# A change to a kernel

A Trainium2 kernel in raw Bass. Each change is traced through the code before it is run; then its result is given, and at the end why.

## The inputs

From the reference program:

~~~python
kernel_name = 'mk_xattn_ffn_d1_seqx_r2_e5b600'
~~~

The reference program's inputs, by name, type and shape:

~~~text
x: float32 [16, 224, 512]
ctx_768: float32 [16, 750, 384]
mask_BxS2_bk0: bool [16, 750]
L0_xattn_W_q: float32 [512, 512]
L0_xattn_W_k: float32 [384, 512]
L0_xattn_W_v: float32 [384, 512]
L0_xattn_W_o: float32 [512, 512]
L0_xattn_b_o: float32 [512]
L0_ffn_Wr: float32 [512, 8]
L0_ffn_W1: float32 [8, 512, 2048]
L0_ffn_W2: float32 [8, 2048, 512]
~~~

## The kernel

This version passes the check below. Parts that the changes do not touch are left out, as marked.

~~~python
from contextlib import ExitStack
import concourse.bass as bass
from concourse import mybir
F32 = mybir.dt.float32
F32R = mybir.dt.float32r
I32 = mybir.dt.int32
U32 = mybir.dt.uint32
U8 = mybir.dt.uint8
ALU = mybir.AluOpType
ACT = mybir.ActivationFunctionType
AX = mybir.AxisListType
B, S, D = 16, 224, 512
SK, DC = 750, 384
H, DH = 8, 64
E, F = 8, 2048
NTOK = B * S
CAP = 1120
R = 112
NT = NTOK // R
KC = 125
NKEY = 2 * KC
DCH, CCH = D // 128, DC // 128
# ... lines 23 to 28 left out
CAPT = (CAP + 127) // 128
BLK = 3
NBLK = CAPT // BLK
FCH = F // 128
ZCOLS = 128
NDUMP = CAPT * 128
def f32(ap):
    return ap.bitcast(F32)
def wait_unless_first(engine, sem, value):
    if not isinstance(value, int) or value > 0:
        engine.wait_ge(sem, value)
def held(engine, passed, sem, value):
    engine.wait_ge(sem, value)
    engine.sem_inc(passed, 1)
def preamble(nc, T, A):
    with ExitStack() as ctx:
# ... lines 45 to 47 left out
        sem = lambda n: ctx.enter_context(nc.semaphore(n))
        b_in, mask_in, cleared, ident_done = sem("b_in"), sem("mask_in"), sem("cleared"), sem("ident_done")
# ... lines 50 to 52 left out
        def _(sp):
# ... lines 54 to 59 left out
        def _(pool):
# ... lines 61 to 68 left out
        def _(dve):
# ... lines 70 to 82 left out
        def _(pe):
# ... lines 84 to 140 left out
def attention_short(nc, T, A):
    with ExitStack() as ctx:
        def sb(name, shape, dt=F32):
            return ctx.enter_context(nc.sbuf_tensor(name, shape, dt))
        def psum(name):
            return ctx.enter_context(nc.psum_tensor(name, [128, 512], F32))
        def sem(name):
            return ctx.enter_context(nc.semaphore(name))
# ... lines 149 to 151 left out
        xn2 = sb("xn2", [R, TP, D])
        xT = [sb(f"xT_{k}", [128, DCH, TP * R], F32R) for k in ("hi", "lo")]
        cT = [sb(f"cT_{k}", [128, CCH, TP * KC], F32R) for k in ("hi", "lo")]
        qz = [[sb(f"q{h}_{k}", [128, 2, TP * R], F32R) for k in ("hi", "lo")] for h in range(2)]
        kT = [sb(f"k_{k}", [128, 2, TP * KC], F32R) for k in ("hi", "lo")]
        v_sb = [sb(f"v_{k}", [KC, TP, HP, 192], F32R) for k in ("hi", "lo")]
        P = sb("probs", [R, 4, 2, NKEY])
        pT = [sb(f"pT_{k}", [KC, 2, 2 * S], F32R) for k in ("hi", "lo")]
        oT = [sb(f"oT_{k}", [128, HP, TP * R], F32R) for k in ("hi", "lo")]
# ... lines 161 to 180 left out
        passed = sem("passed")
# ... lines 182 to 202 left out
        def _(sp):
# ... lines 204 to 232 left out
        def _(pool):
# ... lines 234 to 240 left out
            def iteration(p, nxt):
# ... lines 242 to 244 left out
                for u in range(NU):
# ... lines 246 to 248 left out
                    nc.gpsimd.tensor_tensor(P[:, u % 4], P[:, u % 4], rsum[:, u % 4, :].unsqueeze(2).to_broadcast([R, 2, NKEY]),
                                            ALU.mult).then_inc(normed, 1)
# ... lines 251 to 263 left out
        def _(act):
            def split_hi(p, nxt, kind, i):
                act.wait_ge(proj_mm, ring(p, nxt, kind, i) + 1)
                src = bank(p, nxt, kind, i)
                if kind == "fx":
                    nc.scalar.activation(xT[0][:, i, :], src[:, 0:TP * R], ACT.Copy).then_inc(proj_hi, 1)
                elif kind == "fc":
                    nc.scalar.activation(cT[0][:, i, :], src[:, 0:TP * KC], ACT.Copy).then_inc(proj_hi, 1)
                elif kind == "v":
                    nc.scalar.activation(v_sb[0][:, i, :, 0:64], v_half(src, 0), ACT.Copy)
                    nc.scalar.activation(v_sb[0][:, i, :, 128:192], v_half(src, 1), ACT.Copy).then_inc(proj_hi, 1)
                elif kind == "q":
                    nc.scalar.activation(qz[0][0][0:64, i % 2, :], src[0:64, 0:TP * R], ACT.Copy)
                    nc.scalar.activation(qz[1][0][64:128, i % 2, :], src[64:128, 0:TP * R], ACT.Copy).then_inc(proj_hi, 1)
                else:
                    nc.scalar.activation(kT[0][:, i % 2, :], src[:, 0:TP * KC], ACT.Copy).then_inc(proj_hi, 1)
            def iteration(p, nxt):
                for kind, i in split_steps(nxt):
# ... lines 282 to 290 left out
                    elif kind == "t":
                        act.wait_ge(t_mm, NU * p + i + 1)
                        nc.scalar.activation(pT[0][:, i % 2, :], psT[i % 2][0:KC, 0:2 * S], ACT.Copy).then_inc(pt_hi, 1)
                    elif kind == "o" and i % 2:
                        j, hp, b = i // 2, i // 4, (i // 2) % 2
                        act.wait_ge(o_mm, NU // 2 * p + j + 1)
                        nc.scalar.activation(oT[0][:, hp, b * S:(b + 1) * S], psO[j % 2][:, 0:S], ACT.Copy).then_inc(o_hi, 1)
            def split_weight(name):
                at, n = PARTS[name]
                for c in range(at, at + n):
                    act.wait_ge(w_in[c % NS], 16 * (c // NS + 1))
                    nc.scalar.activation(T["w_hi"][:, c, :], ring_slots[c % NS], ACT.Copy).then_inc(w_hi, 1)
# ... lines 303 to 314 left out
        def _(dve):
            def split_lo(p, nxt, kind, i):
# ... lines 317 to 330 left out
                nc.vector.tensor_tensor(o, a, f32(h), ALU.subtract).then_inc(proj_done, 1)
# ... lines 332 to 349 left out
            def mask_bias(n):
                dve.wait_ge(m_in, 32 * n)
                nc.vector.tensor_scalar(mb[:], m_sb[:], 1.0, BIG, ALU.subtract, ALU.mult).then_inc(mbias, 1)
                dve.wait_ge(mbias, n)
            def tail_stats(p, nxt, t):
# ... lines 355 to 357 left out
                nc.vector.tensor_tensor(xr[:, t, :], bank(p, nxt, "wo", t)[0:R, :], xr[:, t, :], ALU.add).then_inc(proj_done, 1)
# ... lines 359 to 362 left out
            def tail_apply(p, t):
                dve.wait_ge(rs2_done, TP * p + t + 1)
                nc.vector.tensor_scalar(xn2[:, t, :], xr[:, t, :], mv2[:, t, 0:1], rs2[:, t:t + 1],
                                        ALU.subtract, ALU.mult).then_inc(xn2_done, 1)
            def iteration(p, nxt):
                for kind, i in steps(nxt):
# ... lines 369 to 388 left out
                    elif kind == "t":
                        dve.wait_ge(pt_hi, NU * p + i + 1)
                        nc.vector.tensor_tensor(pT[1][:, i % 2, :], psT[i % 2][0:KC, 0:2 * S], f32(pT[0][:, i % 2, :]),
                                                ALU.subtract).then_inc(pt_lo, 1)
                    elif kind == "o" and i % 2:
                        j, hp, b = i // 2, i // 4, (i // 2) % 2
                        dve.wait_ge(o_hi, NU // 2 * p + j + 1)
                        nc.vector.tensor_tensor(oT[1][:, hp, b * S:(b + 1) * S], psO[j % 2][:, 0:S],
                                                f32(oT[0][:, hp, b * S:(b + 1) * S]), ALU.subtract).then_inc(o_lo, 1)
# ... lines 398 to 423 left out
            def split_weight(name):
                at, n = PARTS[name]
                for c in range(at, at + n):
                    dve.wait_ge(w_hi, c + 1)
                    nc.vector.tensor_tensor(T["w_lo"][:, c, :], ring_slots[c % NS], f32(T["w_hi"][:, c, :]),
                                            ALU.subtract).then_inc(w_lo, 1)
# ... lines 430 to 439 left out
        def _(pe):
            ident = T["ident"]
            def product(out, stationary, moving, n, first=True, last=True):
                for c in range(n):
                    for j, (a, b) in enumerate(((0, 0), (0, 1), (1, 0))):
                        mm = nc.tensor.matmul(out, stationary(a, c), moving(b, c), start=first and c == 0 and j == 0,
                                              stop=last and c == n - 1 and j == 2, skip_group_check=True)
                return mm
# ... lines 448 to 547 left out
        for it in range(2):
            out += [("s", h, it), ("pT", h, it), ("o", h, it)]
    for it in range(2):
        out += [("oT", 0, it), ("wo", 0, it), ("x2T", 0, it), ("lg", 0, it)]
    return out
def attention_general(nc, T, A):
    with ExitStack() as ctx:
        def sb(name, shape, dt=F32):
            return ctx.enter_context(nc.sbuf_tensor(f"g_{name}", shape, dt))
        def sem(name):
            return ctx.enter_context(nc.semaphore(f"g_{name}"))
        NK, HALF = SK // KC, SK // 2
# ... lines 560 to 562 left out
        x_sb, xr, xn2, c_sb = sb("x", [R, 2, D]), sb("xr", [R, 2, D]), sb("xn2", [R, 2, D]), sb("c", [KC, NK, DC])
        m_sb, mb, P = sb("m", [R, SK], U8), sb("mask_bias", [R, SK]), sb("probs", [R, SK])
        xT, cT = sb("xT", [128, DCH, 2 * R]), sb("cT", [128, CCH, SK])
# ... lines 566 to 573 left out
        passed = sem("passed")
# ... lines 575 to 580 left out
        def _(sp):
# ... lines 582 to 586 left out
            with sp.Fori(0, B) as b:
# ... lines 588 to 593 left out
                sp.dma_start(m_sb[:], A["mask"][bass.ds(b, 1), :].partition_broadcast(R)).then_inc(m_in, 16)
# ... lines 595 to 597 left out
                sp.dma_start(rows(A["xn2"]), xn2[:]).then_inc(xn2_out, 16)
# ... lines 599 to 601 left out
        def _(pool):
            def rstd(n, cols, v, r):
                pool.wait_ge(var, n)
                nc.gpsimd.tensor_tensor(r, v, T["eps"][0:R, 0:cols], ALU.add).then_inc(eps, 1)
                pool.wait_ge(eps, n)
                nc.gpsimd.tensor_tensor(r, r, T["mhalf"][0:R, 0:cols], ALU.pow).then_inc(rs_done, 1)
# ... lines 608 to 612 left out
        def _(act):
# ... lines 614 to 618 left out
        def _(dve):
            dve.sem_inc(taken, 1)
            with dve.Fori(0, B) as b:
                done = [0]
                def then(ins):
                    done[0] += 1
                    ins.then_inc(step, 1)
                    held(dve, passed, step, GSTEPS * b + done[0])
# ... lines 627 to 634 left out
                for it in range(2):
                    nc.vector.tensor_scalar(x_sb[:, it, :], x_sb[:, it, :], mv[:, it, 0:1], rs[:, it:it + 1],
                                            ALU.subtract, ALU.mult).then_inc(xn_done, 1)
# ... lines 638 to 640 left out
                for n, (kind, i, it) in enumerate(ORDER):
# ... lines 642 to 676 left out
                    elif kind == "wo":
                        nc.vector.tensor_tensor(xr[:, it, :], ps[0][0:R, :], xr[:, it, :], ALU.add).then_inc(x2_done, 1)
# ... lines 679 to 682 left out
                        nc.vector.tensor_scalar(xn2[:, it, :], xr[:, it, :], mv[:, it, 0:1], rs[:, it:it + 1],
                                                ALU.subtract, ALU.mult).then_inc(xn2_done, 1)
# ... lines 685 to 693 left out
        def _(pe):
            ident = T["ident"]
            def product(out, stationary, moving, n):
                for c in range(n):
                    mm = nc.tensor.matmul(out, stationary(c), moving(c), start=c == 0, stop=c == n - 1)
                return mm
            pe.wait_ge(w_in, 64)
            with pe.Fori(0, B) as b:
                for n, (kind, i, it) in enumerate(ORDER):
                    pe.wait_ge(taken, 1 + TAKEN * b + sum(k != "wo" for k, _, _ in ORDER[:n]))
# ... lines 704 to 726 left out
                            mm = nc.tensor.matmul(ps[k][0:R, 0:HALF], qT[:, mine], kT[:, k * HALF:(k + 1) * HALF], start=True, stop=True)
                    elif kind == "pT":
                        for j in range(NK):
                            at = j % (NK // 2) * R
                            mm = nc.tensor.transpose(ps[j // (NK // 2)][0:KC, at:at + R], P[:, j * KC:(j + 1) * KC], ident[0:R, 0:R])
                    elif kind == "o":
                        mm = product(ps[0][0:R, 0:DH], lambda c: pT[:, c, :], lambda c: v_sb[:, c, i * DH:(i + 1) * DH], NK)
                    elif kind in ("oT", "x2T"):
                        src = o_sb if kind == "oT" else xn2
                        for c in range(DCH):
                            mm = nc.tensor.transpose(ps[0][:, c * R:(c + 1) * R], src[:, it, c * 128:(c + 1) * 128], ident[0:R, 0:R])
                    elif kind == "wo":
                        mm = product(ps[0][0:R, :], lambda c: oT[:, c, :], lambda c: wo[:, c, :], DCH)
                    else:
                        mm = product(ps[0][0:R, 0:E], lambda c: x2T[:, c, :], lambda c: T["wr"][:, c, :], DCH)
                    mm.then_inc(made, 1)
def over_experts(ap):
    return ap.rearrange("p e t -> p t e")
def each_expert(ap):
    return ap.unsqueeze(1).to_broadcast([R, E, NT])
def each_token(ap):
# ... lines 748 to 757 stand in the diff
BEFORE = 5
def piece(T, k, pair, j):
    if j < 2:
        return T["w1"][k][:, 2 * j:2 * j + 2, pair * 256:(pair + 1) * 256]
    return T["w2"][k][:, 2 * pair + j - 2, :]
def staged(T, pair, j):
    s = T["stage"][:, pair % 2, j, :]
    return s.rearrange("p (c f) -> p c f", c=2) if j < 2 else s
def load_pair(sp, T, A, e, pair):
    w = A["w1"][bass.ds(e, 1)].rearrange("o (c p) f -> p (o c) f", p=128)
    sp.dma_start(T["stage"][:, pair % 2, 0:2, :].rearrange("p j (c f) -> p (j c) f", c=2),
                 w[:, :, pair * 256:(pair + 1) * 256]).then_inc(T["w_in"][pair % 2], 16)
    w = A["w2"][bass.ds(e, 1)].rearrange("o (c p) n -> p (o c) n", p=128)
    sp.dma_start(T["stage"][:, pair % 2, 2:4, :], w[:, 2 * pair:2 * pair + 2, :]).then_inc(T["w_in"][pair % 2], 16)
def split_pair_hi(act, nc, T, e, pair, j):
    act.wait_ge(T["w_in"][pair % 2], 32 * (WPAIRS // 2 * e + pair // 2 + 1))
    nc.scalar.activation(piece(T, 0, pair, j), staged(T, pair, j), ACT.Copy).then_inc(T["w_hi_done"], 1)
def split_pair_lo(engine, T, e, pair, j):
    engine.wait_ge(T["w_hi_done"], PIECES * (WPAIRS * e + pair) + j + 1)
    engine.tensor_tensor(piece(T, 1, pair, j), staged(T, pair, j), f32(piece(T, 0, pair, j)), ALU.subtract).then_inc(T["w_lo_done"], 1)
def router(nc, T, A):
    with ExitStack() as ctx:
        def sb(name, shape, dt=F32):
            return ctx.enter_context(nc.sbuf_tensor(name, shape, dt))
        def sem(name):
            return ctx.enter_context(nc.semaphore(name))
# ... lines 784 to 786 left out
        iota_i, iota_t, dump_i = sb("iota_i", [R, 128], I32), sb("iota_t_i", [R, CAPT], I32), sb("dump_i", [128, CAPT], I32)
        red, cnt, over = sb("red", [R, 4, NT]), sb("cnt", [R, E]), sb("over", [1, 2])
        more = sb("more_f", [1, E, NBLK])
# ... lines 790 to 794 left out
        def _(sp):
            for pair in range(EARLY):
                load_pair(sp, T, A, 0, pair)
            sp.wait_ge(T["dump_cleared"], 16 * CAPT)
        @block.gpsimd
        def _(pool):
            nc.gpsimd.iota(rank_i[:], pattern=[[-1, E], [0, NT]], base=E, channel_multiplier=0).then_inc(iotas, 1)
            nc.gpsimd.iota(id_i[:], pattern=[[R, NT]], base=0, channel_multiplier=1).then_inc(iotas, 1)
            nc.gpsimd.iota(iota_i[:], pattern=[[1, 128]], base=0, channel_multiplier=0).then_inc(iotas, 1)
            nc.gpsimd.iota(iota_t[:], pattern=[[1, CAPT]], base=0, channel_multiplier=0).then_inc(iotas, 1)
            nc.gpsimd.iota(dump_i[:], pattern=[[128, CAPT]], base=NTOK, channel_multiplier=1).then_inc(iotas, 1)
            nc.gpsimd.memset(T["ones_m"][:], 1.0).then_inc(consts, 1)
            nc.gpsimd.memset(T["after"][:], 1.0).then_inc(consts, 1)
            nc.gpsimd.memset(T["not_first"][:], 1.0).then_inc(consts, 1)
# ... lines 809 to 811 left out
            nc.gpsimd.memset(T["not_first"][:, :, 0:1], 0.0).then_inc(consts, 1)
# ... lines 813 to 816 left out
        def _(dve):
            done = [0]
            def then(ins):
                done[0] += 1
                ins.then_inc(step, 1)
                dve.wait_ge(step, done[0])
# ... lines 823 to 825 left out
            nc.vector.tensor_copy(T["iota"][:], iota_i[:])
            nc.vector.tensor_copy(T["iota_t"][:], iota_t[:])
            nc.vector.tensor_copy(T["dump"][:], dump_i[:])
            nc.vector.tensor_copy(T["vals"][:, :, :, 0], each_expert(id_i[:]))
            nc.vector.memset(T["vals"][:, :, :, 3], 1.0)
            then(nc.vector.tensor_reduce(red[:, 0, :], over_experts(logits[:]), AX.X, ALU.max))
            nc.vector.tensor_tensor(z[:], logits[:], each_expert(red[:, 0, :]), ALU.subtract).then_inc(shifted, 1)
# ... lines 833 to 847 left out
            then(nc.vector.tensor_tensor(T["has"][:], sel[:, 0], sel[:, 1], ALU.add))
            then(nc.vector.tensor_tensor(T["gate"][:], probs[:], T["has"][:], ALU.mult))
            nc.vector.tensor_copy(T["gate_hi"][:], T["gate"][:])
            nc.vector.tensor_copy(T["keep"][:], T["has"][:])
            then(nc.vector.tensor_reduce(cnt[:], T["has"][:], AX.X, ALU.add))
            nc.vector.tensor_copy(T["vals"][:, :, :, 1], f32(T["gate_hi"][:]))
            nc.vector.tensor_tensor(T["vals"][:, :, :, 2], T["gate"][:], f32(T["gate_hi"][:]), ALU.subtract)
# ... lines 855 to 859 left out
            nc.vector.tensor_copy(T["more"][:], more[:].rearrange("p e k -> p (e k)"))
# ... lines 861 to 863 left out
        def _(act):
# ... lines 865 to 870 left out
        def _(pe):
# ... lines 872 to 874 left out
def threshold(nc, T):
    with ExitStack() as ctx:
        def sb(name, shape, dt=F32):
            return ctx.enter_context(nc.sbuf_tensor(name, shape, dt))
        def sem(name):
            return ctx.enter_context(nc.semaphore(name))
        low, cand, bit, add_i = sb("low", [R, E], I32), sb("cand", [R, E], I32), sb("bit", [R, E], I32), sb("add_i", [R, E], I32)
        take, cnt, quota = sb("take", [R, E]), sb("tcnt", [R, E]), sb("quota", [R, E])
        ge, above, tie, before = sb("ge", [R, E, NT]), sb("above", [R, E, NT]), sb("tie", [R, E, NT]), sb("before_t", [R, E, NT])
# ... lines 884 to 889 left out
        def _(dve):
            def then(ins, at):
                ins.then_inc(step, 1)
                dve.wait_ge(step, at)
            then(nc.vector.memset(low[:], 0), 1)
            then(nc.vector.memset(bit[:], 1 << (BITS - 1)), 2)
            with dve.Fori(0, BITS) as i:
                at = SETUP + PER * i
                then(nc.vector.tensor_tensor(cand[:], low[:], bit[:], ALU.bitwise_or), at + 1)
                then(nc.vector.tensor_tensor(ge[:], T["gate"][:], each_token(cand[:].bitcast(F32)), ALU.is_ge), at + 2)
                then(nc.vector.tensor_tensor(ge[:], ge[:], T["has"][:], ALU.mult), at + 3)
                nc.vector.tensor_reduce(cnt[:], ge[:], AX.X, ALU.add).then_inc(part, 1)
# ... lines 902 to 908 left out
            then(nc.vector.tensor_tensor(above[:], T["gate"][:], least, ALU.is_gt), n + 1)
            then(nc.vector.tensor_tensor(above[:], above[:], T["has"][:], ALU.mult), n + 2)
            then(nc.vector.tensor_tensor(tie[:], T["gate"][:], least, ALU.is_equal), n + 3)
            then(nc.vector.tensor_tensor(tie[:], tie[:], T["has"][:], ALU.mult), n + 4)
            nc.vector.tensor_reduce(cnt[:], above[:], AX.X, ALU.add).then_inc(part, 1)
            dve.wait_ge(counted, BITS + 1)
            then(nc.vector.tensor_scalar(quota[:], ps[0:R, 0:E], -1.0, float(CAP), ALU.mult, ALU.add), n + 5)
            then(nc.vector.tensor_tensor_scan(flat(before[:]), flat(T["not_first"][:]), flat(tie[:]), 0.0, ALU.mult, ALU.add), n + 6)
            nc.vector.tensor_tensor(before[:], before[:], tie[:], ALU.subtract).then_inc(part, 1)
            dve.wait_ge(ranked, 1)
            then(nc.vector.tensor_tensor(ge[:], ps[0:R, 0:E * NT].rearrange("p (e t) -> p e t", e=E), each_token(quota[:]), ALU.is_lt), n + 7)
            then(nc.vector.tensor_tensor(tie[:], tie[:], ge[:], ALU.mult), n + 8)
            then(nc.vector.tensor_tensor(T["keep"][:], above[:], tie[:], ALU.add), n + 9)
        @block.tensor
        def _(pe):
            with pe.Fori(0, BITS + 1) as i:
                pe.wait_ge(part, i + 1)
                nc.tensor.matmul(ps[0:R, 0:E], T["ones_m"][:], cnt[:], start=True, stop=True).then_inc(counted, 1)
            pe.wait_ge(part, BITS + 2)
            nc.tensor.matmul(ps[0:R, 0:E * NT], T["after"][:], flat(tie[:]), start=True, stop=False)
            nc.tensor.matmul(ps[0:R, 0:E * NT], T["ones_m"][:], flat(before[:]), start=False, stop=True).then_inc(ranked, 1)
        @block.gpsimd
        def _(pool):
            pool.wait_ge(step, SETUP + PER * BITS + 9)
        @block.scalar
        def _(act):
            act.wait_ge(step, SETUP + PER * BITS + 9)
        @block.sync
# ... lines 937 to 942 stand in the diff
    with ExitStack() as ctx:
        def sb(name, shape, dt=F32):
            return ctx.enter_context(nc.sbuf_tensor(name, shape, dt))
        def psum(name):
            return ctx.enter_context(nc.psum_tensor(name, [128, 512], F32))
# ... lines 948 to 1127 stand in the diff
            nc.vector.tensor_tensor(before[:], before[:], T["keep"][:], ALU.subtract).then_inc(marks, 1)
            for bank in (*psH, psY[BLK - 1]):
                s = nc.vector.memset(bank[:], 0.0)
            s.then_inc(cleared, 1)
            dve.wait_ge(placed, 1)
            pos = psI[0:R, 0:E * NT].rearrange("p (e t) -> p e t", e=E)
            nc.vector.tensor_copy(pos_i[:, 0], pos).then_inc(prep, 1)
            dve.wait_ge(prep, 2)
            nc.vector.tensor_scalar(pos_i[:, 1], pos_i[:, 0], 7, None, ALU.logical_shift_right).then_inc(prep, 1)
            dve.wait_ge(prep, 3)
            nc.vector.tensor_copy(T["slot_tile"][:], pos_i[:, 1])
            nc.vector.tensor_scalar(pos_i[:, 0], pos_i[:, 0], 127, None, ALU.bitwise_and).then_inc(prep, 1)
            dve.wait_ge(prep, 4)
            nc.vector.tensor_copy(before[:], pos_i[:, 0]).then_inc(prep, 1)
            dve.wait_ge(prep, 5)
            nc.vector.scalar_tensor_tensor(out=flat(before[:]), in0=flat(before[:]), scalar=1.0, in1=flat(T["keep"][:]),
                                           op0=ALU.add, op1=ALU.mult).then_inc(prep, 1)
# ... lines 1145 to 1163 stand in the diff
                for c in chunks:
                    for j, (a, b) in enumerate(((0, 0), (0, 1), (1, 0))):
# ... lines 1166 to 1175 stand in the diff
                    m = tile_rows(k, t)
# ... lines 1177 to 1245 stand in the diff
        "ident": sb("ident", [128, 128]), "ones": sb("ones", [128, 1]), "mhalf": sb("mhalf", [128, TP]), "eps": sb("eps", [128, TP]),
        "minus_one": sb("minus_one", [128, 2]),
        "flag": sb("flag", [1, 1], I32), "logits": sb("logits", [R, E, NT]),
# ... lines 1249 to 1258 stand in the diff
    }
def expert_weights(nc, T, ctx):
    T["w1"] = [ctx.enter_context(nc.sbuf_tensor(f"w1_{k}", [128, DCH, F], F32R)) for k in ("hi", "lo")]
    T["w2"] = [ctx.enter_context(nc.sbuf_tensor(f"w2_{k}", [128, FCH, D], F32R)) for k in ("hi", "lo")]
    T["stage"] = ctx.enter_context(nc.sbuf_tensor("stage", [128, 2, PIECES, 512], F32))
    T["w_in"] = [ctx.enter_context(nc.semaphore(f"w_in{i}")) for i in range(2)]
    T["w_hi_done"], T["w_lo_done"] = (ctx.enter_context(nc.semaphore(f"w_split_{k}")) for k in ("hi", "lo"))
def flag_value(nc, T):
    return nc.values_load(T["flag"][0:1, 0:1], min_val=0, max_val=1, skip_runtime_bounds_check_because="it is a comparison's result")
def build(nc, x, ctx, mask, wq, wk, wv, wo, bo, wr, w1, w2, out):
    A = dict(x=x.rearrange("b s d -> (b s) d"), ctx=ctx, mask=mask.bitcast(U8).rearrange("(b k) -> b k", b=B), wq=wq, wk=wk, wv=wv, wo=wo,
             bo=bo, wr=wr, w1=w1, w2=w2, out=out)
    A["xn2"] = nc.dram_tensor("xn2_rows", [NTOK, D], F32, kind="Internal").ap()
    with ExitStack() as stack:
        T = persistent(nc, stack)
        T["dump_cleared"] = stack.enter_context(nc.semaphore("dump_cleared"))
        with ExitStack() as att:
            sb = lambda name, shape, dt=F32: att.enter_context(nc.sbuf_tensor(name, shape, dt))
            T["w_hi"], T["w_lo"] = sb("w_hi", [128, WCH, D], F32R), sb("w_lo", [128, WCH, D], F32R)
            T["bias"], T["wr"] = sb("bias", [R, D]), sb("wr", [128, DCH, E])
            T["zrow"] = sb("zrow", [128, ZCOLS])
# ... lines 1280 to 1311 left out
~~~

## The check

Each version is built for the chip and then run in the instruction-level simulator with its race detector on. The run must end, and the outputs must be finite and agree with the reference within bounds. A version can fail by a data race, a semaphore race, a deadlock, NaN or inf, wrong values, a read of memory that it has not written, or a refusal by the build. The simulator fills memory that was never written with NaN and refuses most reads of bytes that still belong to an earlier tile.

## Change 1, to the kernel above

~~~diff
--- before.py
+++ after.py
@@ -748,10 +748,8 @@
     return ap.unsqueeze(2).to_broadcast([R, E, NT])
 def flat(ap):
     return ap.rearrange("p e t -> p (e t)")
-STEPS = NBLK * FCH
 PIECES = 4
 WPAIRS = FCH // 2
-QUART = NT // 4
 EARLY = 2
 EARLY_LO = 1
 POOL_PAIRS = 4
@@ -937,6 +935,11 @@
         def _(sp):
             sp.wait_ge(step, SETUP + PER * BITS + 9)
 TILES = ((0, 1, 8), (2, 3, 7), (4, 5, 6))
+NBLOCKS = E * NBLK
+GROUP = 4
+GROUPS = NT // GROUP
+SLOT_STEPS = 5
+TURN_AT = 8
 def tile_rows(k, t):
     return min(128, CAP - TILES[k][t] * 128)
 def experts(nc, T, A):
@@ -948,180 +951,159 @@
         def sem(name):
             return ctx.enter_context(nc.semaphore(name))
         w1, w2 = T["w1"], T["w2"]
-        xg, xT = sb("xg", [128, BLK, D]), [sb(f"xgT_{k}", [128, DCH, BLK * 128], F32R) for k in ("hi", "lo")]
+        xg, ys = T["xg"], T["ys"]
+        xT = [[sb(f"xgT{i}_{k}", [128, DCH, BLK * 128], F32R) for k in ("hi", "lo")] for i in range(2)]
         hT = [sb(f"hT_{k}", [128, 2, BLK * 128], F32R) for k in ("hi", "lo")]
-        ys = sb("ys", [128, BLK, D])
-        onehot, moves = sb("onehot", [R, 2, QUART, 128], F32R), sb("moves", [R, NT, CAPT, 4], F32R)
-        eq_t, before, pos_i = sb("eq_t", [R, NT, CAPT]), sb("before", [R, E, NT]), sb("pos_i", [R, 2, E, NT], I32)
+        onehot, moves = sb("onehot", [R, 2, GROUP, 128], F32R), sb("moves", [R, NT, CAPT, 4], F32R)
+        eq_t = sb("eq_t", [R, NT, CAPT])
+        before, pos_i = T["before"], T["pos_i"]
         slot, gsum = sb("slot", [128, CAPT, 4]), sb("gsum", [128, 3, CAPT])
-        gid = [sb(f"gid_{k}", [128, CAPT], I32) for k in ("next", "now")]
-        sid = [sb(f"sid_{k}", [128, CAPT], I32) for k in ("next", "now")]
-        gate = [sb(f"slot_gate_{k}", [128, CAPT]) for k in ("next", "now")]
+        gid = [sb(f"gid{i}", [128, CAPT], I32) for i in range(2)]
+        sid = [sb(f"sid{i}", [128, CAPT], I32) for i in range(2)]
+        gate = [sb(f"slot_gate{i}", [128, CAPT]) for i in range(2)]
         psY, psH, psX, psI = [psum(f"psY{i}") for i in range(BLK)], [psum("psH0"), psum("psH1")], [psum("psX0"), psum("psX1")], psum("psI")
         gathered, scattered = sem("gathered"), sem("scattered")
         x_mm, x_hi, x_lo = sem("x_mm"), sem("x_hi"), sem("x_lo")
         h_mm, h_hi, h_lo = sem("h_mm"), sem("h_hi"), sem("h_lo")
         y_mm, y_done = sem("y_mm"), sem("y_done")
         marks, placed, prep = sem("marks"), sem("placed"), sem("prep")
-        moves_done, onehot_done, slot_mm, slot_step, slots_next, slots_now = (
-            sem("moves_done"), sem("onehot_done"), sem("slot_mm"), sem("slot_step"), sem("slots_next"), sem("slots_now"))
-        eq_done, passed, cleared = sem("eq_done"), sem("passed"), sem("y_cleared")
-        SLOT_STEPS = 5
+        eq_done, moves_done, onehot_done, slot_mm, slot_step, slots_ready = (
+            sem("eq_done"), sem("moves_done"), sem("onehot_done"), sem("slot_mm"), sem("slot_step"), sem("slots_ready"))
+        cleared = sem("y_cleared")
         block = ctx.enter_context(nc.Block())
         def cols(k):
             return sum(tile_rows(k, t) for t in range(BLK))
-        def refresh(e, k, f):
-            if isinstance(e, int) and e == 0 and k == 0:
-                return (BEFORE + f // 2, 2 * (f % 2)) if f < 2 * (WPAIRS - BEFORE) else None
-            if k == NBLK - 1 and f >= 2:
-                return (f - 2) // 2, 2 * (f % 2)
+        def refresh(n, f):
+            e, k = divmod(n, NBLK)
+            if n == 0:
+                return (0, BEFORE + f // 2, 2 * (f % 2)) if f < 2 * (WPAIRS - BEFORE) else None
+            if k == NBLK - 1 and f >= 2 and e + 1 < E:
+                return e + 1, (f - 2) // 2, 2 * (f % 2)
             if k == 0 and f < 2:
-                return WPAIRS - 1, 2 * f
+                return e, WPAIRS - 1, 2 * f
             return None
+        def turned(n, f):
+            return f - TURN_AT if n + 1 < NBLOCKS and 0 <= f - TURN_AT < DCH else None
         @block.sync
         def _(sp):
-            def load(e, pair):
-                sp.wait_ge(T["w_lo_done"], PIECES * (WPAIRS * e + pair - 1))
-                load_pair(sp, T, A, e, pair)
-            for pair in range(EARLY, WPAIRS):
-                load(0, pair)
-            with sp.Fori(1, E) as e:
-                for pair in range(WPAIRS):
-                    load(e, pair)
+            for e in range(E):
+                for pair in range(EARLY if e == 0 else 0, WPAIRS):
+                    sp.wait_ge(T["w_lo_done"], PIECES * (WPAIRS * e + pair - 1))
+                    load_pair(sp, T, A, e, pair)
             sp.wait_ge(scattered, 16 * CAPT * E)
         @block.gpsimd
         def _(pool):
-            def gather(k, ids, sem, value):
-                held(pool, passed, sem, value)
+            def gather(n):
+                e, k = divmod(n, NBLK)
+                if k == 0:
+                    pool.wait_ge(slots_ready, e + 1)
+                if n:
+                    pool.wait_ge(x_mm, DCH * n)
                 for t in range(BLK):
-                    n = tile_rows(k, t)
-                    c = TILES[k][t]
+                    m, c = tile_rows(k, t), TILES[k][t]
                     nc.gpsimd.indirect_dma_start(
-                        out=xg[0:n, t, :], out_offset=None, in_=A["xn2"],
-                        in_offset=bass.IndirectOffsetOnAxis(ap=ids[0:n, c:c + 1].bitcast(U32), axis=0)).then_inc(gathered, 16)
-            def scatter(e, k):
-                held(pool, passed, y_done, CAPT * e + BLK * (k + 1))
+                        out=xg[0:m, t, :], out_offset=None, in_=A["xn2"],
+                        in_offset=bass.IndirectOffsetOnAxis(ap=gid[e % 2][0:m, c:c + 1].bitcast(U32), axis=0)).then_inc(gathered, 16)
+            def scatter(n):
+                e, k = divmod(n, NBLK)
                 for t in range(BLK):
-                    n = tile_rows(k, t)
-                    c = TILES[k][t]
+                    m, c = tile_rows(k, t), TILES[k][t]
+                    pool.wait_ge(y_done, BLK * n + t + 1)
                     nc.gpsimd.indirect_dma_start(
-                        out=A["out"], out_offset=bass.IndirectOffsetOnAxis(ap=sid[1][0:n, c:c + 1].bitcast(U32), axis=0),
-                        in_=ys[0:n, t, :], in_offset=None, compute_op=ALU.add).then_inc(scattered, 16)
-            def expert(e, nxt):
-                pool.wait_ge(slots_now, e + 1)
-                gather(1, gid[1], x_mm, DCH * (NBLK * e + 1))
-                gather(2, gid[1], x_mm, DCH * (NBLK * e + 2))
-                scatter(e, 0)
-                if nxt:
-                    pool.wait_ge(slots_next, e + 2)
-                    gather(0, gid[0], x_mm, DCH * (NBLK * e + 3))
-                scatter(e, 1)
-                scatter(e, 2)
+                        out=A["out"], out_offset=bass.IndirectOffsetOnAxis(ap=sid[e % 2][0:m, c:c + 1].bitcast(U32), axis=0),
+                        in_=ys[0:m, t, :], in_offset=None, compute_op=ALU.add).then_inc(scattered, 16)
             for pair in range(EARLY_LO, POOL_PAIRS):
                 for j in range(PIECES):
                     split_pair_lo(nc.gpsimd, T, 0, pair, j)
-            gather(0, gid[0], slots_next, 1)
-            expert(0, True)
-            with pool.Fori(1, E - 1) as e:
-                expert(e, True)
-            expert(E - 1, False)
+            gather(0)
+            gather(1)
+            for n in range(NBLOCKS):
+                if n + 2 < NBLOCKS:
+                    gather(n + 2)
+                scatter(n)
         @block.scalar
         def _(act):
-            def split_x(n, k):
-                for c in range(DCH):
-                    act.wait_ge(x_mm, DCH * n + c + 1)
-                    nc.scalar.activation(xT[0][:, c, 0:cols(k)], psX[c % 2][:, 0:cols(k)], ACT.Copy).then_inc(x_hi, 1)
-            def expert(e, nxt):
-                for k in range(NBLK):
-                    for f in range(FCH):
-                        act.wait_ge(h_mm, STEPS * e + FCH * k + f + 1)
-                        nc.scalar.activation(hT[0][:, f % 2, 0:cols(k)], psH[f % 2][:, 0:cols(k)], ACT.Relu).then_inc(h_hi, 1)
-                        r = refresh(e, k, f)
-                        if r and (k == 0 or nxt):
-                            wait_unless_first(act, y_mm, STEPS * e if k == 0 else STEPS * e + FCH * k + 2 * r[0] + 2)
-                            for j in (r[1], r[1] + 1):
-                                split_pair_hi(act, nc, T, e if k == 0 else e + 1, r[0], j)
-                    if k < NBLK - 1 or nxt:
-                        split_x(NBLK * e + k + 1, (k + 1) % NBLK)
+            def split_x(n, c):
+                m = cols(n % NBLK)
+                act.wait_ge(x_mm, DCH * n + c + 1)
+                nc.scalar.activation(xT[n % 2][0][:, c, 0:m], psX[c % 2][:, 0:m], ACT.Copy).then_inc(x_hi, 1)
             for pair in range(EARLY, BEFORE):
                 for j in range(PIECES):
                     split_pair_hi(act, nc, T, 0, pair, j)
-            split_x(0, 0)
-            expert(0, True)
-            with act.Fori(1, E - 1) as e:
-                expert(e, True)
-            expert(E - 1, False)
+            for c in range(DCH):
+                split_x(0, c)
+            for n in range(NBLOCKS):
+                m = cols(n % NBLK)
+                for f in range(FCH):
+                    act.wait_ge(h_mm, FCH * n + f + 1)
+                    nc.scalar.activation(hT[0][:, f % 2, 0:m], psH[f % 2][:, 0:m], ACT.Relu).then_inc(h_hi, 1)
+                    c = turned(n, f)
+                    if c is not None:
+                        split_x(n + 1, c)
+                    r = refresh(n, f)
+                    if r:
+                        if n and r[2]:
+                            act.wait_ge(y_mm, FCH * n + f - 1)
+                        for j in (r[2], r[2] + 1):
+                            split_pair_hi(act, nc, T, r[0], r[1], j)
         @block.vector
         def _(dve):
-            def split_x(n, k):
-                for c in range(DCH):
-                    dve.wait_ge(x_hi, DCH * n + c + 1)
-                    nc.vector.tensor_tensor(xT[1][:, c, 0:cols(k)], psX[c % 2][:, 0:cols(k)], f32(xT[0][:, c, 0:cols(k)]),
-                                            ALU.subtract).then_inc(x_lo, 1)
+            def split_x(n, c):
+                m = cols(n % NBLK)
+                dve.wait_ge(x_hi, DCH * n + c + 1)
+                nc.vector.tensor_tensor(xT[n % 2][1][:, c, 0:m], psX[c % 2][:, 0:m], f32(xT[n % 2][0][:, c, 0:m]),
+                                        ALU.subtract).then_inc(x_lo, 1)
+            def slot_tiles(e):
+                if e:
+                    dve.wait_ge(moves_done, e)
+                nc.vector.tensor_tensor(eq_t[:], T["iota_t"][:].unsqueeze(1).to_broadcast([R, NT, CAPT]),
+                                        T["slot_tile"][:, e, :].unsqueeze(2).to_broadcast([R, NT, CAPT]),
+                                        ALU.is_equal).then_inc(eq_done, 1)
             def slot_moves(e):
-                nc.vector.tensor_tensor(eq_t[:], T["iota_t"][:].unsqueeze(1).to_broadcast([R, NT, CAPT]),
-                                        T["slot_tile"][:, bass.ds(e, 1), :].rearrange("p o t -> p (o t)").unsqueeze(2)
-                                        .to_broadcast([R, NT, CAPT]), ALU.is_equal).then_inc(eq_done, 1)
                 dve.wait_ge(eq_done, e + 1)
+                if e:
+                    dve.wait_ge(slot_mm, GROUPS * e)
                 nc.vector.tensor_tensor(moves[:], eq_t[:].unsqueeze(3).to_broadcast([R, NT, CAPT, 4]),
-                                        T["vals"][:, bass.ds(e, 1), :, :].rearrange("p o t v -> p (o t) v").unsqueeze(2)
-                                        .to_broadcast([R, NT, CAPT, 4]), ALU.mult).then_inc(moves_done, 1)
+                                        T["vals"][:, e, :, :].unsqueeze(2).to_broadcast([R, NT, CAPT, 4]),
+                                        ALU.mult).then_inc(moves_done, 1)
             def slot_onehot(e, q):
-                if q >= 2:
-                    dve.wait_ge(slot_mm, 4 * e + q - 1)
-                nc.vector.tensor_tensor(onehot[:, q % 2], T["iota"][:].unsqueeze(1).to_broadcast([R, QUART, 128]),
-                                        T["slot_row"][:, bass.ds(e, 1), q * QUART:(q + 1) * QUART]
-                                        .rearrange("p o t -> p (o t)").unsqueeze(2).to_broadcast([R, QUART, 128]),
+                if GROUPS * e + q >= 2:
+                    dve.wait_ge(slot_mm, GROUPS * e + q - 1)
+                nc.vector.tensor_tensor(onehot[:, q % 2], T["iota"][:].unsqueeze(1).to_broadcast([R, GROUP, 128]),
+                                        T["slot_row"][:, e, q * GROUP:(q + 1) * GROUP].unsqueeze(2).to_broadcast([R, GROUP, 128]),
                                         ALU.is_equal).then_inc(onehot_done, 1)
             def slot_ids(e):
                 def then(ins, at):
                     ins.then_inc(slot_step, 1)
                     dve.wait_ge(slot_step, SLOT_STEPS * e + at)
-                dve.wait_ge(slot_mm, 4 * e + 4)
+                dve.wait_ge(slot_mm, GROUPS * (e + 1))
+                if e >= 2:
+                    dve.wait_ge(scattered, 16 * CAPT * (e - 1))
                 then(nc.vector.tensor_copy(slot[:], psI[:, 0:CAPT * 4].rearrange("p (a v) -> p a v", v=4)), 1)
-                nc.vector.tensor_copy(gid[0][:], slot[:, :, 0])
-                nc.vector.tensor_tensor(gate[0][:], slot[:, :, 1], slot[:, :, 2], ALU.add)
+                nc.vector.tensor_copy(gid[e % 2][:], slot[:, :, 0])
+                nc.vector.tensor_tensor(gate[e % 2][:], slot[:, :, 1], slot[:, :, 2], ALU.add)
                 then(nc.vector.tensor_tensor(gsum[:, 0, :], slot[:, :, 3], T["dump"][:], ALU.mult), 2)
                 then(nc.vector.tensor_tensor(gsum[:, 1, :], T["dump"][:], gsum[:, 0, :], ALU.subtract), 3)
                 then(nc.vector.tensor_tensor(gsum[:, 2, :], gsum[:, 1, :], slot[:, :, 0], ALU.add), 4)
-                then(nc.vector.tensor_copy(sid[0][:], gsum[:, 2, :]), 5)
-                nc.vector.tensor_copy(slot[:, :, 0], slot[:, :, 3]).then_inc(slots_next, 1)
-            def slots_take_over(e):
-                dve.wait_ge(slots_next, e + 1)
-                wait_unless_first(dve, scattered, 16 * CAPT * e)
-                nc.vector.tensor_copy(gid[1][:], gid[0][:])
-                nc.vector.tensor_copy(sid[1][:], sid[0][:])
-                nc.vector.tensor_copy(gate[1][:], gate[0][:]).then_inc(slots_now, 1)
-            def y_out(e, k):
-                dve.wait_ge(y_mm, STEPS * e + FCH * (k + 1))
-                dve.wait_ge(slots_now, e + 1)
-                wait_unless_first(dve, scattered, 16 * (CAPT * e + BLK * k))
+                then(nc.vector.tensor_copy(sid[e % 2][:], gsum[:, 2, :]), 5)
+                nc.vector.tensor_copy(slot[:, :, 0], slot[:, :, 3]).then_inc(slots_ready, 1)
+            def y_out(n):
+                e, k = divmod(n, NBLK)
+                dve.wait_ge(y_mm, FCH * (n + 1))
+                if n:
+                    dve.wait_ge(scattered, 16 * BLK * n)
                 for t in range(BLK):
-                    n, c = tile_rows(k, t), TILES[k][t]
-                    nc.vector.tensor_scalar(ys[0:n, t, :], psY[t][0:n, :], gate[1][0:n, c:c + 1], None, ALU.mult).then_inc(y_done, 1)
-            def expert(e, nxt):
-                for k in range(NBLK):
-                    for f in range(FCH):
-                        n = cols(k)
-                        dve.wait_ge(h_hi, STEPS * e + FCH * k + f + 1)
-                        nc.vector.scalar_tensor_tensor(out=hT[1][:, f % 2, 0:n], in0=psH[f % 2][:, 0:n], scalar=0.0,
-                                                       in1=f32(hT[0][:, f % 2, 0:n]), op0=ALU.max, op1=ALU.subtract).then_inc(h_lo, 1)
-                        r = refresh(e, k, f)
-                        if r and (k == 0 or nxt):
-                            for j in (r[1], r[1] + 1):
-                                split_pair_lo(nc.vector, T, e if k == 0 else e + 1, r[0], j)
-                        if k == 0 and f == 8:
-                            slots_take_over(e)
-                        if k == 1 and nxt:
-                            if f == 1:
-                                slot_moves(e + 1)
-                            if f in (3, 5, 7, 9):
-                                slot_onehot(e + 1, (f - 3) // 2)
-                            if f == 12:
-                                slot_ids(e + 1)
-                    if k < NBLK - 1 or nxt:
-                        split_x(NBLK * e + k + 1, (k + 1) % NBLK)
-                    y_out(e, k)
+                    m, c = tile_rows(k, t), TILES[k][t]
+                    nc.vector.tensor_scalar(ys[0:m, t, :], psY[t][0:m, :], gate[e % 2][0:m, c:c + 1], None, ALU.mult).then_inc(y_done, 1)
+            def next_slots(e, f):
+                if f == 1:
+                    slot_tiles(e)
+                if f == 2:
+                    slot_moves(e)
+                if 3 <= f < 3 + GROUPS:
+                    slot_onehot(e, f - 3)
+                if f == 3 + GROUPS + 2:
+                    slot_ids(e)
             nc.vector.tensor_tensor_scan(flat(before[:]), flat(T["not_first"][:]), flat(T["keep"][:]), 0.0,
                                          ALU.mult, ALU.add).then_inc(prep, 1)
             dve.wait_ge(prep, 1)
@@ -1145,19 +1127,36 @@
             dve.wait_ge(prep, 6)
             nc.vector.tensor_scalar(T["slot_row"][:], before[:], -1.0, None, ALU.add).then_inc(prep, 1)
             dve.wait_ge(prep, 7)
+            slot_tiles(0)
             slot_moves(0)
-            for q in range(4):
+            for q in range(GROUPS):
                 slot_onehot(0, q)
             slot_ids(0)
             dve.wait_ge(T["w_lo_done"], PIECES * POOL_PAIRS)
             for pair in range(POOL_PAIRS, BEFORE):
                 for j in range(PIECES):
                     split_pair_lo(nc.vector, T, 0, pair, j)
-            split_x(0, 0)
-            expert(0, True)
-            with dve.Fori(1, E - 1) as e:
-                expert(e, True)
-            expert(E - 1, False)
+            for c in range(DCH):
+                split_x(0, c)
+            for n in range(NBLOCKS):
+                e, k = divmod(n, NBLK)
+                for f in range(FCH):
+                    m = cols(k)
+                    dve.wait_ge(h_hi, FCH * n + f + 1)
+                    nc.vector.scalar_tensor_tensor(out=hT[1][:, f % 2, 0:m], in0=psH[f % 2][:, 0:m], scalar=0.0,
+                                                   in1=f32(hT[0][:, f % 2, 0:m]), op0=ALU.max, op1=ALU.subtract).then_inc(h_lo, 1)
+                    if f == 0 and n:
+                        y_out(n - 1)
+                    c = turned(n, f)
+                    if c is not None:
+                        split_x(n + 1, c)
+                    r = refresh(n, f)
+                    if r:
+                        for j in (r[2], r[2] + 1):
+                            split_pair_lo(nc.vector, T, r[0], r[1], j)
+                    if k == 1 and e + 1 < E:
+                        next_slots(e + 1, f)
+            y_out(NBLOCKS - 1)
         @block.tensor
         def _(pe):
             def product(out, stationary, moving, chunks, first, last):
@@ -1166,10 +1165,11 @@
                         mm = nc.tensor.matmul(out, stationary(a, c), moving(b, c), start=first and c == chunks[0] and j == 0,
                                               stop=last and c == chunks[-1] and j == 2, skip_group_check=True)
                 return mm
-            def turn(n, k, c):
+            def turn(n, c):
+                k = n % NBLK
                 if c == 0:
                     pe.wait_ge(gathered, 16 * BLK * (n + 1))
-                if c >= 2:
+                if DCH * n + c >= 2:
                     pe.wait_ge(x_lo, DCH * n + c - 1)
                 at = 0
                 for t in range(BLK):
@@ -1177,69 +1177,67 @@
                     mm = nc.tensor.transpose(psX[c % 2][:, at:at + m], xg[0:m, t, c * 128:(c + 1) * 128], T["ident"][0:m, 0:m])
                     at += m
                 mm.then_inc(x_mm, 1)
-            def hidden(e, k, f, n):
+            def hidden(n, f, tiles):
+                e, k = divmod(n, NBLK)
+                m = cols(k) if tiles == BLK else tiles * 128
                 if f == 0:
-                    pe.wait_ge(x_lo, DCH * (NBLK * e + k + 1))
+                    pe.wait_ge(x_lo, DCH * (n + 1))
                 if k == 0 and f % 2 == 0:
                     pe.wait_ge(T["w_lo_done"], PIECES * (WPAIRS * e + f // 2 + 1))
-                if f >= 2 or k > 0:
-                    pe.wait_ge(h_lo, STEPS * e + FCH * k + f - 1)
-                product(psH[f % 2][:, 0:n], lambda a, c: w1[a][:, c, f * 128:(f + 1) * 128], lambda b, c: xT[b][:, c, 0:n],
+                if FCH * n + f >= 2:
+                    pe.wait_ge(h_lo, FCH * n + f - 1)
+                product(psH[f % 2][:, 0:m], lambda a, c: w1[a][:, c, f * 128:(f + 1) * 128], lambda b, c: xT[n % 2][b][:, c, 0:m],
                         range(DCH), True, True).then_inc(h_mm, 1)
-            def output(e, k, f, tiles):
-                pe.wait_ge(h_lo, STEPS * e + FCH * k + f + 1)
-                if f == 0:
-                    wait_unless_first(pe, y_done, CAPT * e + BLK * k)
+            def output(n, f, tiles):
+                pe.wait_ge(h_lo, FCH * n + f + 1)
                 for t in range(tiles):
-                    m = tile_rows(k, t)
+                    m = tile_rows(n % NBLK, t)
+                    if f == 0 and n:
+                        pe.wait_ge(y_done, BLK * (n - 1) + t + 1)
                     mm = product(psY[t][0:m, :], lambda a, c: hT[a][:, f % 2, t * 128:t * 128 + m], lambda b, c: w2[b][:, f, :],
                                  range(1), f == 0, f == FCH - 1)
                 mm.then_inc(y_mm, 1)
             def slot_product(e, q):
-                pe.wait_ge(onehot_done, 4 * e + q + 1)
+                pe.wait_ge(onehot_done, GROUPS * e + q + 1)
                 if q == 0:
                     pe.wait_ge(moves_done, e + 1)
-                for t in range(QUART):
+                for t in range(GROUP):
                     mm = nc.tensor.matmul(psI[:, 0:CAPT * 4], onehot[:, q % 2, t, :],
-                                          moves[:, q * QUART + t].rearrange("p a v -> p (a v)"),
-                                          start=q == 0 and t == 0, stop=q == 3 and t == QUART - 1, skip_group_check=True)
+                                          moves[:, q * GROUP + t].rearrange("p a v -> p (a v)"),
+                                          start=q == 0 and t == 0, stop=q == GROUPS - 1 and t == GROUP - 1, skip_group_check=True)
                 mm.then_inc(slot_mm, 1)
-            def expert_block(e, k, nxt, tiles):
-                more = k < NBLK - 1 or nxt
-                n, k2 = NBLK * e + k + 1, (k + 1) % NBLK
-                for f in range(FCH):
-                    hidden(e, k, f, cols(k) if tiles == BLK else tiles * 128)
-                    if f == FCH - 1 and more:
-                        turn(n, k2, 0)
-                        turn(n, k2, 1)
-                    if f:
-                        output(e, k, f - 1, tiles)
-                    if k == 1 and nxt and f in (4, 6, 8, 10):
-                        slot_product(e + 1, (f - 4) // 2)
-                if more:
-                    turn(n, k2, 2)
-                    turn(n, k2, 3)
-                output(e, k, FCH - 1, tiles)
-            def expert(e, nxt):
-                for k in range(NBLK):
-                    full = nc.values_load(T["more"][0:1, bass.ds(e * NBLK + k, 1)], engines=(mybir.EngineType.PE,), min_val=0,
-                                          max_val=1, skip_runtime_bounds_check_because="it is a comparison's result")
-                    with pe.If(full == 1):
-                        expert_block(e, k, nxt, BLK)
-                    with pe.Else():
-                        expert_block(e, k, nxt, BLK - 1)
+            def steps_from_one(n, tiles):
+                e, k = divmod(n, NBLK)
+                for f in range(1, FCH):
+                    hidden(n, f, tiles)
+                    c = turned(n, f)
+                    if c is not None:
+                        turn(n + 1, c)
+                    if k == 1 and e + 1 < E and 4 <= f < 4 + GROUPS:
+                        slot_product(e + 1, f - 4)
+                    output(n, f - 1, tiles)
+            def more(n):
+                return nc.values_load(T["more"][0:1, n:n + 1], engines=(mybir.EngineType.PE,), min_val=0,
+                                      max_val=1, skip_runtime_bounds_check_because="it is a comparison's result")
             pe.wait_ge(marks, 1)
             nc.tensor.matmul(psI[0:R, 0:E * NT], T["after"][:], flat(T["keep"][:]), start=True, stop=False)
             nc.tensor.matmul(psI[0:R, 0:E * NT], T["ones_m"][:], flat(before[:]), start=False, stop=True).then_inc(placed, 1)
-            for q in range(4):
+            for q in range(GROUPS):
                 slot_product(0, q)
             for c in range(DCH):
-                turn(0, 0, c)
+                turn(0, c)
             pe.wait_ge(cleared, 1)
-            expert(0, True)
-            with pe.Fori(1, E - 1) as e:
-                expert(e, True)
-            expert(E - 1, False)
+            hidden(0, 0, BLK)
+            full = more(0)
+            for n in range(NBLOCKS):
+                with pe.If(full == 1):
+                    steps_from_one(n, BLK)
+                with pe.Else():
+                    steps_from_one(n, BLK - 1)
+                if n + 1 < NBLOCKS:
+                    hidden(n + 1, 0, BLK)
+                    full = more(n + 1)
+                output(n, FCH - 1, BLK)
 def persistent(nc, ctx):
     sb = lambda name, shape, dt=F32: ctx.enter_context(nc.sbuf_tensor(name, shape, dt))
     return {
@@ -1249,10 +1247,13 @@
     }
 def routing(nc, ctx):
     sb = lambda name, shape, dt=F32: ctx.enter_context(nc.sbuf_tensor(name, shape, dt))
+    xg, ys = sb("xg", [128, BLK, D]), sb("ys", [128, BLK, D])
+    table = lambda of, i: of[0:R, i // 2, i % 2 * E * NT:(i % 2 + 1) * E * NT].rearrange("p (e t) -> p e t", e=E)
     return {
-        "gate": sb("gate", [R, E, NT]), "has": sb("has", [R, E, NT]), "keep": sb("keep", [R, E, NT]),
-        "gate_hi": sb("gate_hi", [R, E, NT], F32R), "vals": sb("vals", [R, E, NT, 4]),
-        "slot_tile": sb("slot_tile", [R, E, NT]), "slot_row": sb("slot_row", [R, E, NT]), "not_first": sb("not_first", [R, E, NT]),
+        "xg": xg, "ys": ys,
+        "gate": table(xg, 0), "has": table(xg, 1), "keep": table(xg, 2), "not_first": table(xg, 3), "before": table(xg, 4),
+        "gate_hi": table(ys, 0).bitcast(F32R), "pos_i": ys[0:R, 1, :].bitcast(I32).rearrange("p (k e t) -> p k e t", k=2, e=E),
+        "vals": sb("vals", [R, E, NT, 4]), "slot_tile": sb("slot_tile", [R, E, NT]), "slot_row": sb("slot_row", [R, E, NT]),
         "ones_m": sb("ones_m", [R, R]), "after": sb("after", [R, R]), "iota": sb("iota", [R, 128]),
         "iota_t": sb("iota_t", [R, CAPT]), "dump": sb("dump", [128, CAPT]),
         "more": sb("more", [1, E * NBLK], I32),
~~~

### Trace

1. Hunks in order.
   - Constants: `STEPS` and `QUART` go; `NBLOCKS`=24, `GROUP`=4, `GROUPS`=8, `SLOT_STEPS`=5 and `TURN_AT`=8 come.
   - Experts' buffers: `xg`/`ys` come from T, `xT` doubles, `onehot` halves, `before`/`pos_i` are views, and `gid`/`sid`/`gate` alternate by expert.
   - `refresh` and `turned` index by block n.
   - SP, Pool, ACT and DVE loops are unrolled; `held`, `slots_take_over` and `slots_now` go.
   - DVE setup adds `slot_tiles(0)`; the main loop delays `y_out(n-1)` to f=0 of block n.
   - PE: `turn` moves to f=8..11, `hidden(n+1,0)` goes before `output(n,15)`, and `If` covers only `steps_from_one`.
   - `routing`: small tables become views of `xg`/`ys`.

2. Space. `xT` adds 2·4·384·4 = 12288 B. `onehot` saves 4096, `before` 1024, `pos_i` 2048, and five routing tables 5120. The sum is 12288, so the experts' peak grows by 0 bytes. Router and threshold hold about 7 KiB more, but without the experts' buffers.

3. Do the views overlap? E*NT=256, so `xg` [.,3,512] holds gate and has in row 0, keep and not_first in row 1, before in the first half of row 2. `gate_hi` takes `ys` row 0, `pos_i` all of row 1 (2·8·32=512). All are disjoint, the shapes match their uses, and every view starts at partition 0.

4. Can `gather(0)` overwrite a live table in `xg`? It waits `slots_ready` ≥ 1, set at the end of `slot_ids(0)`. That follows `wait_ge(slot_mm, 8)`, after PE's placement matmuls on keep and before. The last DVE read of before is the `slot_row` op, waited at `prep` 7. `gate_hi` and `pos_i` in `ys` are read by DVE before its own first `y_out`. No live reader remains.

5. Gather ring on the single `xg`. `gather(1)` waits `x_mm` ≥ 4, `gather(2)` ≥ 8, `gather(23)` ≥ 92: every turn of block n-1 has read `xg`. PE's `gathered` ≥ 48n preceded those turns, so only one block's gathers are in flight on that semaphore. The DMA warning about two streams filling one count is met.

6. Could Pool's order `gather(n+2)` before `scatter(n)` deadlock? For n=1, `gather(3)` waits `slots_ready` ≥ 2, given at f=13 of block 1. There `slot_ids(1)` needs `slot_mm` ≥ 16; PE issues product 7 at f=11. `scatter(0)` was already issued in iteration 0, after `gather(2)`, whose `x_mm` ≥ 8 comes at f=11 of block 0. In block 4, `y_out(3)` waits `scattered` ≥ 144; `scatter(2)` follows `gather(4)`, needing `x_mm` ≥ 16, reached in block 2. The last iterations have no gather. No cycle.

7. Scatter and id reuse. `y_out(n)` waits `scattered` ≥ 48n before rewriting `ys`, so accumulates of consecutive blocks never overlap. `slot_ids(e)` waits 144(e-1); DVE already waited that value in `y_out(3(e-1))` at f=0 of the same block, so later partial increments cannot satisfy it early. Old `sid[e%2]` readers have finished. Its `gate` half was last read by `y_out(3(e-2)+2)`, earlier on DVE; the scatters that the 144(e-1) counts waited for its `y_done`.

8. Slot building. `slot_onehot(1,0)` waits `slot_mm` ≥ 7, product 6 of expert 0, which used slot 0. `slot_onehot(1,7)` waits 14. DVE makes q at f=3+q; PE consumes it at f=4+q after `hidden(f)`, and DVE's wait concerns product q-2 at PE step q+2. `moves` waits `slot_mm` 8e, `eq_t` waits `moves_done` e. `slot_step` reaches 5e+5. Each count agrees.

9. Transposes inside a block. `turn(n+1,c)` waits `x_lo` ≥ 4(n+1)+c-1, so `psX[c%2]` was drained by split c-2. ACT and DVE handle c at the same f as PE, after their h work. `xT[(n+1)%2]` was last read by `hidden(n-1,15)`; the TensorE skill page states that matmuls finish in program order, so ACT's `x_mm` wait covers it.

10. `hT` and `psH` across the block edge. `hidden(n+1,0)` waits `h_lo` ≥ 16n+15, releasing `psH[0]`. ACT then writes `hT[0]` slot 0, last read by `output(n,14)`, issued earlier. Slot 1 is rewritten after `hidden(n+1,1)`, behind `output(n,15)`. DVE does h_lo (n+1,0) and then waits `y_mm` ≥ 16(n+1), from `output(n,15)`, which needs only h_lo (n,15). `output(n+1,0)` waits `y_done` 3n+t+1. This closes.

11. Weight refresh. At f=2 of k=2, ACT has `h_mm` ≥ 16n+3, so w1 columns of f=0,1 are free. At f=3 it waits `y_mm` ≥ 16n+2, freeing w2 rows 0,1; f=15 waits 16n+14 for pair 6. Pair 7 follows in the next block: f=0 has `h_mm` 16n+1, f=1 waits `y_mm` 16n. DVE's low part follows `w_hi_done` in the same order. SP's load of pair 0 of e waits 4(8e-1), pair 6 of e-1 split, matching its stage half. Block 0 does pairs 5..7 at f=0..5, before `hidden(0,10)`.

12. The short branch is the oddest place. With `tiles`=2, `psY[2]` gets no f=0..14 products, yet `output(n,15,BLK)` writes it with `start=False`. Is that a stale or NaN read? DVE memset `psY[2]` and both `psH` banks to 0.0 and PE waited `cleared`. As the PSUM skill page says, such a matmul adds or overwrites by the bit; either is finite here, since `hT` columns beyond 256 come from cleared or earlier finite `psH` values. `more`'s computation is left out, but its use for skipping tile 2 is as before; an empty tile's gates are zero, so `ys` gets zeros. A later full block restarts with `start=True`.

13. Is that write ordered after `y_out(n-1)` reads `psY[2]`, as the branch waits only t=0,1? PE first waits `h_lo` ≥ 16n+16; DVE increments those after its `y_out(n-1)` at f=0, and `y_out` for t=2 precedes them on the in-order queue. `y_out(n)` waits `y_mm`, incremented by the t=2 matmul.

14. Weighing. Twenty-four `values_load` calls may press on registers; no printed line settles that. No fault was traced. The riskiest access is the `psY[2]` accumulation, closed by the memset with `cleared` and `h_lo`. The forecast is a pass.

Verdict before the run: it passes the check (chance of passing: 80 in 100).

### Result

The version passed the check. It also gave the right result on a Trainium2 chip.

## Why change 1 passed

A near version failed with a semaphore race:

~~~text
SemaphoreRace: DVE (I-8159) waits for semaphore $186 scattered >= 16, which can be met by Pool (I-5926) (incremented it to 16) and also by Pool (I-5934) (incremented it to 48): on hardware the wait may pass after either.
~~~

From that version to this one:

~~~diff
--- before.py
+++ after.py
@@ -1091,8 +1091,8 @@
                 e, k = divmod(n, NBLK)
                 dve.wait_ge(y_mm, FCH * (n + 1))
+                if n:
+                    dve.wait_ge(scattered, 16 * BLK * n)
                 for t in range(BLK):
                     m, c = tile_rows(k, t), TILES[k][t]
-                    if n:
-                        dve.wait_ge(scattered, 16 * (BLK * (n - 1) + t + 1))
                     nc.vector.tensor_scalar(ys[0:m, t, :], psY[t][0:m, :], gate[e % 2][0:m, c:c + 1], None, ALU.mult).then_inc(y_done, 1)
             def next_slots(e, f):
~~~

The easiest place to break is the reuse of the single `ys`. Pool sends a block's three tiles out as separate indirect DMAs, each adding 16 to the one semaphore `scattered`, and nothing orders their completions. The deciding rule is on the DMA skill page: with two DMAs in flight on one semaphore, a wait for a partial count can pass before the earlier DMA has landed. The message enforces the same rule.

The near version waited inside the tile loop for `16 * (BLK * (n - 1) + t + 1)`. For n=1, t=0 that is 16. The message says Pool I-5926 (to 16) or I-5934 (to 48) can meet it, likely the first and third scatters of block 0. A pass at 16 therefore does not show that tile 0 has left `ys`.

This version places `dve.wait_ge(scattered, 16 * BLK * n)` before the loop. For n=1 that is 48, which needs all three scatters. Block 1's scatters wait on `y_done`, which DVE raises only after that wait, so no later increment can supply the count. The same holds for each n: only one block's scatters are in flight. The earlier kernel had this whole-block total too, `16 * (CAPT * e + BLK * k)`.

The trace in hindsight. The forecast was right. Step 7 decided it: it reads the wait as 48n, before `ys` is rewritten. It argues from overlap between blocks and does not say that three unordered scatters of one block share the count; step 5 applies that warning only to `gathered`. Step 14 names `psY[2]` as the riskiest access, while the near run failed at `scattered`.

Step 12 is false in "its use for skipping tile 2 is as before": the earlier short branch skipped all 16 output steps for tile 2, this one skips 15 and runs f=15. Its other argument, finite data and zero gates, stands. How `more` is computed rested on left-out lines. The pass settles the doubt over 24 `values_load` calls for this build.

To carry over. When waits on a semaphore shared by several DMAs are moved or regrouped, check that each increment a wait does not count is ordered after that wait or after the increments that it counts.
